# A change to a kernel

A Trainium2 kernel in raw Bass. Each change is traced through the code before it is run; then its result is given, and at the end why.

## The inputs

From the reference program:

~~~python
kernel_name = 'mk_recurrent_d2_jaxref_r8_b9d7a4'
~~~

The reference program's inputs, by name, type and shape:

~~~text
L0_attn_x: float32 [2, 1024, 256]
L0_attn_Wq: float32 [2048, 256]
L0_attn_Wk: float32 [512, 256]
L0_attn_Wv: float32 [512, 256]
L0_attn_Wo: float32 [256, 2048]
L0_ffn_gate_weight: float32 [8, 256]
L0_ffn_gate_up_weights: float32 [8, 352, 256]
L0_ffn_down_weights: float32 [8, 256, 176]
L0_ffn_shared_gate_up: float32 [704, 256]
L0_ffn_shared_down: float32 [256, 352]
L1_attn_W_in: float32 [8224, 256]
L1_attn_W_out: float32 [256, 2048]
L1_attn_gamma: float32 [2048]
L1_attn_beta: float32 [2048]
L1_attn_D: float32 [32, 64]
L1_ffn_wq_gate: int32 [704, 256]
L1_ffn_s_gate: float32 [704]
L1_ffn_wq_up: int32 [704, 256]
L1_ffn_s_up: float32 [704]
L1_ffn_wq_down: int32 [256, 704]
L1_ffn_s_down: float32 [256]
~~~

## The kernel

This version passes the check below. Parts that the changes do not touch are left out, as marked.

~~~python
from contextlib import ExitStack
import numpy as np
import concourse.bass as bass
from concourse import mybir
P = 128
F32 = mybir.dt.float32
F32R = mybir.dt.float32r
I32 = mybir.dt.int32
ALU = mybir.AluOpType
ACT = mybir.ActivationFunctionType
AX = mybir.AxisListType
B = 2
T = 1024
DM = 256
KT = DM // P
NC = T // P
HALF = 512
INNER = 2048
NT = INNER // P
KVH, REP = 4, 4
ROT = REP + 1
# ... lines 22 to 25 left out
NF0 = 14
# ... lines 27 to 30 left out
NF1 = 6
NF = NF0 + NF1
FW = KT * 2 * P + DM
HP = 16
XZBC = 4 * P
YSLOTS = 3
# ... lines 37 to 39 left out
SH = 32
LN_EPS = 1e-5
# ... lines 42 to 50 stand in the diff
def split_ssm(b, h):
    return b * (PARTS * KVH + HP) + PARTS * KVH + h
def expert_rows(tile):
    f, rows = tile * P, []
    while f < tile * P + P:
        end = min((f // FE + 1) * FE, tile * P + P)
        rows.append((f // FE, f - tile * P, end - tile * P))
# ... lines 58 to 63 stand in the diff
    def done(self, n):
        return n + 1 + self.credit
    def free(self, n, depth):
        return n + 1 + self.credit - depth
def build(nc, a):
    with ExitStack() as ctx:
        events = {}
        def event(name, owner, credit=16):
            e = Event(ctx.enter_context(nc.semaphore(name)), credit)
            events.setdefault(owner, []).append(e)
            return e
        def sem(name):
            return ctx.enter_context(nc.semaphore(name))
        def fixed(name, shape, dt=F32):
            return ctx.enter_context(nc.sbuf_tensor(name, shape, dt))
        x_res = fixed("x_res", [P, NC, DM])
        gate = fixed("gate", [P, NC, DM])
        xnT = [fixed(f"xnT_{s}", [P, KT, T], F32R) for s in ("hi", "lo")]
        ident4 = fixed("ident4", [P, HALF])
        causal = fixed("causal", [P, P])
        earlier = fixed("earlier", [P, NE * NE])
        w_out = fixed("w_out", [P, NT, DM])
        w_raw = fixed("w_raw", [P, KT * QKV])
        s_dn = fixed("s_dn", [P, DM])
        s_gu = fixed("s_gu", [P, NF1, 2])
# ... lines 89 to 94 stand in the diff
        ln_sd = fixed("ln_sd", [P, NC, 1])
        ln_rs = fixed("ln_rs", [P, NC, 1])
        eps = fixed("eps", [P, 1])
# ... lines 98 to 109 left out
            def shared(name, shape, dt=F32):
                return made.enter_context(nc.sbuf_tensor(name, shape, dt))
            return made, shared
        done, shared = group()
        fw_raw = shared("fw_raw", [P, 2, FW])
        done.close()
        done, shared = group()
# ... lines 117 to 121 left out
        done, shared = group()
# ... lines 123 to 125 left out
        done, shared = group()
        yt = shared("yt", [P, HP, T])
        done.close()
        done, shared = group()
# ... lines 130 to 146 left out
        done, shared = group()
# ... lines 148 to 161 left out
        done, shared = group()
# ... lines 163 to 181 left out
        done, shared = group()
        dec_e = shared("dec_e", [SH, T])
        dec_t = shared("dec_t", [SH, T])
        dec_s = shared("dec_s", [SH, T])
        dec_p = shared("dec_p", [SH, T])
        dec_w = shared("dec_w", [SH, T])
# ... lines 188 to 198 stand in the diff
        shared("below", [P, (max(att_early_end, ssm_early_end, out0_end) - nc.sbuf_base) // 4])
        fw = [[shared(f"fw_{s}0", [P, FW], F32R) for s in ("hi", "lo")], fw1]
        done.close()
        done, shared = group()
# ... lines 203 to 207 left out
        ps = ctx.enter_context(nc.psum_tensor("ps", [P, 8, 512], F32))
# ... lines 209 to 214 left out
        w_out_in = sem("w_out_in")
# ... lines 216 to 222 left out
        own_dve, own_act, a_clear = sem("own_dve"), sem("own_act"), sem("att_state_clear")
        rin_step, in_step, s_prep = sem("den_step"), sem("inner_ln_step"), sem("dec_prefix_step")
# ... lines 225 to 229 left out
        ln_hi, ln_lo = event("ln_hi", "act"), event("ln_lo", "dve")
# ... lines 231 to 235 left out
        f_gu, f_silu, f_comb = event("f_gu", "pe"), event("f_silu", "act"), event("f_comb", "pool")
        f_hid, f_hi, f_lo = event("f_hid", "dve"), event("f_hi", "act"), event("f_lo", "dve")
        f_dn, f_sum = event("f_dn", "pe"), event("f_sum", "dve")
# ... lines 239 to 243 left out
        a_nd, a_out = event("a_nd", "pe"), event("a_out", "act")
        s_loga, s_dec = event("s_loga", "pe"), event("s_dec", "act")
# ... lines 246 to 249 left out
        s_pz, s_z = event("s_pz", "pe"), event("s_z", "act")
        s_sc, s_mt, s_up, s_st = event("s_sc", "pe"), event("s_mt", "dve"), event("s_up", "pe"), event("s_st", "dve")
# ... lines 252 to 258 stand in the diff
        p_shift, p_base, p_gate = event("p_shift", "act"), event("p_base", "pool"), event("p_gate", "act")
        p_sg, p_res = event("p_sg", "dve"), event("p_res", "dve")
# ... lines 261 to 265 left out
        def end_phase(eng, b, phase):
            eng.drain().then_inc(phase_end, 1)
            eng.wait_ge(phase_end, 4 * (b * PHASES + phase + 1))
        block = ctx.enter_context(nc.Block())
        @block.sync
        def _(sp):
# ... lines 272 to 287 left out
            for b in range(0, B):
# ... lines 289 to 315 left out
                sp.dma_start(dec_dram[1], dec_p[:]).then_inc(dec_out, 16)
                sp.wait_ge(suffix_step, SUFFIX * (b + 1))
                sp.dma_start(dec_dram[2], dec_w[:]).then_inc(dec_out, 16)
                sp.wait_ge(dec_out, 48 * (b + 1))
                for h in range(HP):
                    n = b * HP + h
# ... lines 322 to 328 stand in the diff
                        toks = slice(hf * HALF, (hf + 1) * HALF)
                        sp.wait_ge(s_scan.sem, s_scan.done(2 * u - 1))
                        sp.dma_start(dec[:], dec_dram[0, 2 * h:2 * h + 2, toks].partition_broadcast(P)).then_inc(dec_in, 16)
                        sp.wait_ge(s_bw.sem, s_bw.done(u - 1))
# ... lines 333 to 346 left out
        def _(pool):
# ... lines 348 to 351 left out
            for b in range(0, B):
                def weights_lo(k, part):
                    n = b * NF + k
                    cols, hi, lo = ((slice(0, KT * 2 * P), f_wgh, f_wgl), (slice(KT * 2 * P, FW), f_wdh, f_wdl))[part]
# ... lines 356 to 382 left out
                def att_rotate(n, hf, r):
                    step, k = (2 * n + hf) * ROT + r, (hf * ROT + r) % 2
# ... lines 385 to 401 left out
                att_rotate(b * KVH, 1, 0)
# ... lines 403 to 410 stand in the diff
                    pool.wait_ge(f_hid.sem, f_hid.done(2 * (b * NF + NF0)))
                    nc.gpsimd.memset(w[:, :, P - 1:P], 1.0)
                    nc.gpsimd.tensor_copy(w[:, :, 0:P - 1], dec_t[:].rearrange("p (c t) -> p c t", t=P)[:, :, 1:P]).then_inc(suffix_step, 1)
                    for k in range(SUFFIX - 1):
                        reach = 1 << k
                        pool.wait_ge(f_hid.sem, f_hid.done(2 * (b * NF + NF0) + 1 + k))
# ... lines 417 to 443 left out
                for c in range(NC):
                    n = b * NC + c
                    pool.wait_ge(p_shift.sem, p_shift.done(n))
                    nc.gpsimd.tensor_tensor(shift[:, c % 2, :], shift[:, c % 2, :], affine[:, 1, :], ALU.add).then_inc(p_base.sem, 1)
                    pool.wait_ge(p_base.sem, p_base.done(3 * n))
# ... lines 449 to 455 stand in the diff
            def three_passes(out, left, right):
                steps = [(k, l, r) for k in range(KT) for l, r in SPLITS]
# ... lines 458 to 476 stand in the diff
                                      lambda r, kk: xnT[r][:, kk, hf * HALF:(hf + 1) * HALF])
# ... lines 478 to 484 stand in the diff
                pe.wait_ge(f_hi.sem, f_hi.done(u))
                pe.wait_ge(f_lo.sem, f_lo.done(u))
                for j in range(4):
                    c = 4 * hf + j
                    for x, (l, r) in enumerate(SPLITS):
                        mm = nc.tensor.matmul(ps[:, 4 + c // 2, (c % 2) * DM:(c % 2 + 1) * DM], hidT[l][0:rows, hf, j * P:(j + 1) * P],
                                              fw[k % 2][r][0:rows, KT * 2 * P:FW], start=(first and x == 0 and c % 2 == 0),
# ... lines 492 to 520 stand in the diff
                    pe.wait_ge(affine_sum, 2 * NT)
                    pe.wait_ge(s_mt.sem, s_mt.done(2 * last + 1))
# ... lines 523 to 525 left out
                pe.wait_ge(s_btok.sem, s_btok.done(last))
# ... lines 527 to 553 left out
                            mm.then_inc(p_stat.sem, 1)
# ... lines 555 to 561 stand in the diff
                                      lambda r, k: xnT[r][:, k, hf * HALF:(hf + 1) * HALF])
# ... lines 563 to 680 left out
                att_head(KVH - 1, True)
# ... lines 682 to 700 stand in the diff
                def project(bank, part, u):
                    hf, w = u % 2, u // 2 % 2
                    return three_passes(ps[:, bank, :], lambda l, k: w_in[w][l][:, k, part * P:(part + 1) * P],
                                        lambda r, k: xnT[r][:, k, hf * HALF:(hf + 1) * HALF])
                def turn(bank, src):
                    for j in range(4):
                        mm = nc.tensor.transpose(ps[:, bank, j * P:(j + 1) * P], src[:, j * P:(j + 1) * P], ident4[:, 0:P])
                    return mm
# ... lines 709 to 759 left out
                def unit_from_states(u):
                    pe.wait_ge(s_cp.sem, s_cp.done(u))
                    for j in range(4):
# ... lines 763 to 766 left out
                        mm = nc.tensor.matmul(ps[:, 6, j * P:(j + 1) * P], ssm_state[:, c - 1, :], cTp[:, j * P:(j + 1) * P], start=False, stop=True,
                                              skip_group_check=True)
# ... lines 769 to 797 left out
                unit_updates(u)
# ... lines 799 to 805 stand in the diff
            def split_hi(hi, raw):
                nc.scalar.activation(hi, raw, ACT.Copy).then_inc(w_hi.sem, 1)
# ... lines 808 to 869 stand in the diff
                        act.wait_ge(s_pz.sem, s_pz.done(2 * HP * (b + 1) - 1))
                    nc.scalar.activation(wo[0][:, t, :], w_out[:, t, :], ACT.Copy).then_inc(p_wh.sem, 1)
                def y_hi(hf, t):
                    n = (2 * b + hf) * NT + t
                    act.wait_ge(p_mm.sem, p_mm.done(n - YSLOTS))
                    act.wait_ge(s_out.sem, s_out.done(2 * (b * HP + t) + hf))
                    nc.scalar.activation(ys[0][:, n % YSLOTS, :], yt[:, t, hf * HALF:(hf + 1) * HALF], ACT.Copy,
                                         scale=gamma_beta[:, t, 0:1]).then_inc(p_yh.sem, 1)
# ... lines 878 to 889 left out
                last = 2 * HP * (b + 1) - 1
# ... lines 891 to 914 left out
            nc.scalar.activation(w_dec[0][:].rearrange("p k c -> p (k c)"), gate[:, 1, :], ACT.Copy).then_inc(init_step, 1)
            for b in range(0, B):
# ... lines 917 to 923 stand in the diff
                end_phase(act, b, 0)
                act.wait_ge(rt_mm.sem, rt_mm.done(b))
                nc.scalar.activation(rt_T[:].rearrange("p (h t) -> p h t", h=2), ps[0:NE, 2:4, :], ACT.Copy).then_inc(rt_copy.sem, 1)
                silu(b, 0, 0)
                act.wait_ge(rt_dve.sem, rt_dve.done(b * 9 + 2))
                nc.scalar.activation(rt_l[:], rt_l[:], ACT.Exp).then_inc(rt_exp.sem, 1)
# ... lines 930 to 955 left out
                def rope_act(n, hf, r):
                    step, k = (2 * n + hf) * ROT + r, (hf * ROT + r) % 2
# ... lines 958 to 1021 left out
                    att_head(i, False)
# ... lines 1023 to 1033 stand in the diff
                    split_hi(w_in[w][0][:], w_raw[:, 0:KT * XZBC].rearrange("p (k c) -> p k c", k=KT))
# ... lines 1035 to 1047 stand in the diff
                    act.wait_ge(s_px.sem, s_px.done(u))
                    act.wait_ge(s_yg.sem, s_yg.done(u - 2))
                    nc.scalar.activation(xT[:, u % 2, :], ps[:, 2, :], ACT.Copy).then_inc(s_x.sem, 1)
# ... lines 1051 to 1102 left out
                btok_copy(u0)
# ... lines 1104 to 1110 stand in the diff
            def chunk(t, c):
                return t[:, bass.ds(c, 1), :].rearrange("p a d -> p (a d)")
            def ln_stats(n, c, slot, before):
                dve.wait_ge(ln_var.sem, ln_var.done(before))
                nc.vector.bn_stats(ln_st[:, slot, :], chunk(x_res, c)).then_inc(ln_stat.sem, 1)
            def ln_variance(n, slot, before):
                dve.wait_ge(ln_stat.sem, ln_stat.done(n))
                dve.wait_ge(ln_xn.sem, ln_xn.done(before))
                nc.vector.bn_aggr(ln_mv[:, slot, :], ln_st[:, slot, :]).then_inc(ln_var.sem, 1)
            def ln_root(n, slot):
                dve.wait_ge(ln_std.sem, ln_std.done(n))
                nc.vector.reciprocal(ln_rs[:, slot, :], ln_sd[:, slot, :]).then_inc(ln_rstd.sem, 1)
            def ln_norm(n, c, slot, s):
                dve.wait_ge(ln_rstd.sem, ln_rstd.done(n))
# ... lines 1125 to 1146 stand in the diff
                    ins = nc.vector.scalar_tensor_tensor(hidT[1][0:rows, hf, :], hid[0:rows, hf, :], scale, hidT[0][0:rows, hf, :],
                                                         ALU.mult, ALU.subtract)
                ins.then_inc(f_lo.sem, 1)
            def weights_lo1(b, k, part):
                n = b * NF + NF0 + k
                cols, hi, lo = ((slice(0, KT * 2 * P), f_wgh, f_wgl), (slice(KT * 2 * P, FW), f_wdh, f_wdl))[part]
                dve.wait_ge(hi.sem, hi.done(n))
                nc.vector.scalar_tensor_tensor(fw[k % 2][1][:, cols], fw_raw[:, k % 2, cols].bitcast(I32), ZERO_POINT, fw[k % 2][0][:, cols],
                                               ALU.subtract, ALU.subtract).then_inc(lo.sem, 1)
            def ffn0_unit(b, u):
                k, hf = u // 2, u % 2
                n = 2 * (b * NF + k) + hf
                if k < SHARED_TILES:
                    hidden(b, k, hf, f_silu, n)
# ... lines 1161 to 1194 stand in the diff
                        dve.wait_ge(s_sc.sem, s_sc.done(2 * HP * (b + 1) - 1))
                    dve.wait_ge(p_wh.sem, p_wh.done(b * NT + t))
                    nc.vector.tensor_tensor(wo[1][:, t, :], w_out[:, t, :], wo[0][:, t, :], ALU.subtract).then_inc(p_wl.sem, 1)
                def y_low(hf, t):
                    n = (2 * b + hf) * NT + t
                    dve.wait_ge(p_yh.sem, p_yh.done(n))
                    dve.wait_ge(p_mm.sem, p_mm.done(n - YSLOTS))
                    nc.vector.scalar_tensor_tensor(ys[1][:, n % YSLOTS, :], yt[:, t, hf * HALF:(hf + 1) * HALF], gamma_beta[:, t, 0:1],
                                                   ys[0][:, n % YSLOTS, :], ALU.mult, ALU.subtract).then_inc(p_yl.sem, 1)
                def step(k, ins):
                    ins.then_inc(in_step, 1)
                    dve.wait_ge(in_step, 6 * b + k)
# ... lines 1207 to 1218 left out
                def add_gated(c):
                    n = b * NC + c
                    dve.wait_ge(p_mm.sem, p_mm.done((2 * b + c // 4) * NT + NT - 1))
                    dve.wait_ge(p_gate.sem, p_gate.done(n))
                    dve.wait_ge(p_res.sem, p_res.done(n - 2))
                    nc.vector.tensor_tensor(sg1[:, c % 2], ps[:, c, 0:DM], chunk(gate, c), ALU.mult).then_inc(p_sg.sem, 1)
                    dve.wait_ge(p_sg.sem, p_sg.done(n))
                    dve.wait_ge(p_base.sem, p_base.done(3 * n + 2))
                    nc.vector.tensor_tensor(chunk(x_res, c), sg1[:, c % 2], chunk(x_res, c), ALU.add).then_inc(p_res.sem, 1)
# ... lines 1228 to 1248 left out
            for b in range(0, B):
                n0 = b * 2 * NC
# ... lines 1251 to 1256 left out
                ln_variance(n0 + NC - 1, NC - 1, n0 - 1)
                for c in range(NC):
# ... lines 1259 to 1267 stand in the diff
                def routed(k, ins):
# ... lines 1269 to 1322 left out
                def att_next_state(n, c):
# ... lines 1324 to 1331 left out
                    nc.vector.tensor_tensor(nxt, ps[:, 6, 0:P + 1], att_state[:, c % 2, :], ALU.add).then_inc(a_st.sem, 1)
                def att_head(i, last):
                    n = b * KVH + i
                    for hf in range(2):
# ... lines 1336 to 1341 stand in the diff
                        att_next_state(n, c)
# ... lines 1343 to 1360 left out
                        if q_ahead:
# ... lines 1362 to 1367 stand in the diff
                    feature(b * KVH, 0, r - 1)
                feature(b * KVH, 0, REP)
# ... lines 1370 to 1372 left out
                for i in range(0, KVH - 1):
# ... lines 1374 to 1398 stand in the diff
                    dve.wait_ge(s_dec.sem, s_dec.done(b))
# ... lines 1400 to 1432 left out
                def unit_states(u):
                    dve.wait_ge(s_up.sem, s_up.done(u))
                    dve.wait_ge(s_y.sem, s_y.done(u - 2))
                    for j in range(4 - u % 2):
# ... lines 1437 to 1439 left out
                        for h in range(2):
# ... lines 1441 to 1444 left out
                            else:
                                ins = nc.vector.scalar_tensor_tensor(ssm_state[q, c, q], ssm_state[q, c - 1, q], pdec[q, (c + 1) * P - 1:(c + 1) * P],
# ... lines 1447 to 1467 left out
                def affine_sums(t):
                    if t == 0:
                        dve.wait_ge(w_out_in, 16 * 2)
                    for x in range(2):
                        if t == 0:
                            ins = nc.vector.tensor_scalar(affine[:, x, :], w_out[:, t, :], gamma_beta[:, t, x:x + 1], None, ALU.mult)
                        else:
                            dve.wait_ge(affine_sum, 2 * t - 1 + x)
                            ins = nc.vector.scalar_tensor_tensor(affine[:, x, :], w_out[:, t, :], gamma_beta[:, t, x:x + 1], affine[:, x, :],
                                                                 ALU.mult, ALU.add)
                        ins.then_inc(affine_sum, 1)
# ... lines 1479 to 1485 stand in the diff
                    if u in (4, 5):
# ... lines 1487 to 1489 left out
                for hf in range(2):
                    dve.wait_ge(f_dn.sem, f_dn.done(2 * (b * NF + NF - 1) + hf))
                    for x in range(2 * hf, 2 * hf + 2):
                        ins = nc.vector.tensor_tensor(gate[:, 2 * x:2 * x + 2, :], ps[:, 4 + x, :].rearrange("p (c d) -> p c d", c=2),
# ... lines 1494 to 1498 left out
                decayed_scores(u0, 1)
# ... lines 1500 to 1506 stand in the diff
        return np.ascontiguousarray(w.T).reshape(-1, P, w.shape[0]).transpose(1, 0, 2)
# ... lines 1508 to 1541 left out
    g["ident4"] = np.tile(eye, (1, HALF // P))
# ... lines 1543 to 1560 left out
~~~

## The check

Each version is built for the chip and then run in the instruction-level simulator with its race detector on. The run must end, and the outputs must be finite and agree with the reference within bounds. A version can fail by a data race, a semaphore race, a deadlock, NaN or inf, wrong values, a read of memory that it has not written, or a refusal by the build. The simulator fills memory that was never written with NaN and refuses most reads of bytes that still belong to an earlier tile.

## Change 1, to the kernel above

~~~diff
--- before.py
+++ after.py
@@ -42,9 +42,10 @@
 DEN_EPS = 1e-6
 ZERO_POINT = 128.0
 SPLITS = ((0, 0), (0, 1), (1, 0))
-PHASES = 5
+PHASES = 4
 CONSTS = 9
 RAWS = KVH + HP
+EARLY_NORM = 6
 PARTS = 3
 def split_qkv(b, i, part):
     return b * (PARTS * KVH + HP) + PARTS * i + part
@@ -58,6 +59,14 @@
         f = end
     return rows
 COMB_LOADS = [sum(len(expert_rows(t)) for t in range(k, EXPERT_TILES, 2)) for k in range(2)]
+def unit(b, k, hf):
+    u = 2 * (b * NF + k) + hf
+    return u + {(NF0, 1): 1, (NF0 + 1, 0): -1}.get((k, hf), 0)
+def before(b, k, hf):
+    return unit(b, k - 1, hf) if k > 0 else unit(b, k, hf) - 2
+def ffn1(x):
+    return NF0 + FFN1_ORDER[x][0], FFN1_ORDER[x][1]
+FFN1_ORDER = [(0, 0), (1, 0), (0, 1), (1, 1)] + [(k, hf) for k in range(2, NF1) for hf in range(2)]
 class Event:
     def __init__(self, sem, credit):
         self.sem, self.credit = sem, credit
@@ -89,6 +98,7 @@
         router = [fixed(f"router_{s}", [P, KT, NE], F32R) for s in ("hi", "lo")]
         w_dec = [fixed(f"w_dec_{s}", [P, KT, P], F32R) for s in ("hi", "lo")]
         den = fixed("den", [P, NC, KVH * REP])
+        rin = fixed("rin", [P, NC, KVH * REP])
         ssm_state = fixed("ssm_state", [P, STATES, P])
         ln_st = fixed("ln_st", [P, NC, 6])
         ln_mv = fixed("ln_mv", [P, NC, 2])
@@ -188,11 +198,9 @@
         done.close()
         done, shared = group()
         xn = shared("xn", [P, 2, DM])
-        yn = shared("yn", [P, 2, INNER])
-        yT = shared("yT", [P, 2, NT, P])
         sg = shared("sg", [P, 2, DM])
-        rin = shared("rin", [P, 2, NT])
-        rin2 = shared("rin2", [P, 2, NT])
+        wa = [shared(f"wa_{s}", [P, NT, DM], F32R) for s in ("hi", "lo")]
+        yTs = [shared(f"yTs_{s}", [P, YSLOTS, HALF], F32R) for s in ("hi", "lo")]
         out0_end = nc.sbuf_base
         done.close()
         done, shared = group()
@@ -252,7 +260,8 @@
         s_i = event("s_i", "pe")
         s_y, s_yg, s_out = event("s_y", "pe"), event("s_yg", "dve"), event("s_out", "pool")
         s_sq, s_acc = event("s_sq", "act"), event("s_acc", "pool")
-        o_yn, o_tr, o_yT = event("o_yn", "dve"), event("o_tr", "pe"), event("o_yT", "act")
+        o_yn, o_tr = event("o_yn", "pool"), event("o_tr", "pe")
+        o_wh, o_wl, o_yh, o_yl = event("o_wh", "act"), event("o_wl", "dve"), event("o_yh", "act"), event("o_yl", "dve")
         o_mm, o_sg, o_res = event("o_mm", "pe"), event("o_sg", "dve"), event("o_res", "dve")
         p_wh, p_wl, p_yh, p_yl = event("p_wh", "act"), event("p_wl", "dve"), event("p_yh", "act"), event("p_yl", "dve")
         p_mm, p_stat, p_var, p_std, p_nm = event("p_mm", "pe"), event("p_stat", "pe"), event("p_var", "dve"), event("p_std", "act"), event("p_nm", "dve")
@@ -322,7 +331,7 @@
                     if h > 0:
                         weights(split_ssm(b, h), a["w_in"][h], KT * XZBC)
                     if h == 2:
-                        sp.wait_ge(o_mm.sem, o_mm.done(b * NC + NC - 1))
+                        sp.wait_ge(o_wl.sem, o_wl.done(b * NT + NT - 1))
                         sp.dma_start(w_out[:], a["w_out"]).then_inc(w_out_in, 16)
                     for hf in range(2):
                         u = 2 * n + hf
@@ -403,8 +412,16 @@
                 for i in range(0, KVH - 1):
                     att_head(i, False)
                 att_head(KVH - 1, True)
+                def normalised(n):
+                    hf, t = n // NT - 2 * b, n % NT
+                    pool.wait_ge(rin_step, 4 * b + (2 if t < (KVH - 1) * REP else 4))
+                    part = y[:, 4 * hf:4 * hf + 4, t * P:(t + 1) * P]
+                    nc.gpsimd.tensor_tensor(part, part, rin[:, 4 * hf:4 * hf + 4, t:t + 1].broadcast_to([P, 4, P]), ALU.mult).then_inc(o_yn.sem, 1)
+                for n in range(2 * b * NT, 2 * b * NT + EARLY_NORM):
+                    normalised(n)
                 end_phase(pool, b, 2)
-                end_phase(pool, b, 3)
+                for n in range(2 * b * NT + EARLY_NORM, 2 * (b + 1) * NT):
+                    normalised(n)
                 def decay_suffix():
                     w = dec_w[:].rearrange("p (c t) -> p c t", t=P)
                     pool.wait_ge(s_dec.sem, s_dec.done(b))
@@ -449,7 +466,7 @@
                     nc.gpsimd.tensor_tensor(shift[:, c % 2, :], shift[:, c % 2, :], gate[:, c, :], ALU.mult).then_inc(p_base.sem, 1)
                     pool.wait_ge(p_base.sem, p_base.done(3 * n + 1))
                     nc.gpsimd.tensor_tensor(x_res[:, c, :], shift[:, c % 2, :], x_res[:, c, :], ALU.add).then_inc(p_base.sem, 1)
-                end_phase(pool, b, 4)
+                end_phase(pool, b, 3)
         @block.tensor
         def _(pe):
             start(pe, "pe")
@@ -458,19 +475,18 @@
                 for j, (k, l, r) in enumerate(steps):
                     mm = nc.tensor.matmul(out, left(l, k), right(r, k), start=(j == 0), stop=(j == len(steps) - 1))
                 return mm
-            def ln_transposes(n, s):
+            def ln_transposes(n, s, bank):
                 pe.wait_ge(ln_xn.sem, ln_xn.done(n))
                 pe.wait_ge(ln_lo.sem, ln_lo.free(n, 2))
                 for k in range(KT):
-                    mm = nc.tensor.transpose(ps[:, 6 + s, k * P:(k + 1) * P], xn[:, s, k * P:(k + 1) * P], ident4[:, 0:P])
+                    mm = nc.tensor.transpose(ps[:, bank + s, k * P:(k + 1) * P], xn[:, s, k * P:(k + 1) * P], ident4[:, 0:P])
                 mm.then_inc(ln_tr.sem, 1)
             def gate_up(b, k, hf, together=False):
                 n = b * NF + k
-                u = 2 * n + hf
                 if hf == 0:
                     pe.wait_ge(f_wgh.sem, f_wgh.done(n))
                     pe.wait_ge(f_wgl.sem, f_wgl.done(n))
-                pe.wait_ge(f_hid.sem, f_hid.done(u - 2))
+                pe.wait_ge(f_hid.sem, f_hid.done(before(b, k, hf)))
                 for j in range(1 if together else 2):
                     mm = three_passes(ps[:, 2 * hf + j, :],
                                       lambda l, kk: fw[k % 2][l][:, (2 * kk + j) * P:(2 * kk + j + 1) * P],
@@ -478,7 +494,7 @@
                 mm.then_inc(f_gu.sem, 1)
             def down(b, k, hf, first, last, rows=P):
                 n = b * NF + k
-                u = 2 * n + hf
+                u = unit(b, k, hf)
                 if hf == 0:
                     pe.wait_ge(f_wdh.sem, f_wdh.done(n))
                     pe.wait_ge(f_wdl.sem, f_wdl.done(n))
@@ -492,29 +508,35 @@
                                               stop=(last and x == 2), skip_group_check=True)
                 mm.then_inc(f_dn.sem, 1)
             def out_proj0(b):
-                def turn(c, s):
-                    n = b * NC + c
-                    for q in range(4):
-                        pe.wait_ge(o_yn.sem, o_yn.done(4 * n + q))
-                        pe.wait_ge(o_yT.sem, o_yT.done(4 * n + q - 4))
-                        for t in range(4):
-                            mm = nc.tensor.transpose(ps[:, q, t * P:(t + 1) * P], yn[:, s, (4 * q + t) * P:(4 * q + t + 1) * P], ident4[:, 0:P])
-                        mm.then_inc(o_tr.sem, 1)
-                def project(c, s):
-                    n = b * NC + c
-                    pe.wait_ge(o_yT.sem, o_yT.done(4 * n + 3))
-                    pe.wait_ge(o_sg.sem, o_sg.done(n - 2))
-                    for t in range(NT):
-                        mm = nc.tensor.matmul(ps[:, 4 + s, 0:DM], yT[:, s, t, :], w_out[:, t, :], start=(t == 0), stop=(t == NT - 1))
+                def turn(n):
+                    hf, t = n // NT - 2 * b, n % NT
+                    pe.wait_ge(o_yn.sem, o_yn.done(n))
+                    pe.wait_ge(o_yl.sem, o_yl.done(n - 2))
+                    for j in range(4):
+                        mm = nc.tensor.transpose(ps[:, n % 2, j * P:(j + 1) * P], y[:, 4 * hf + j, t * P:(t + 1) * P], ident4[:, 0:P])
+                    mm.then_inc(o_tr.sem, 1)
+                def project(n):
+                    hf, t = n // NT - 2 * b, n % NT
+                    if hf == 0:
+                        pe.wait_ge(o_wh.sem, o_wh.done(b * NT + t))
+                        pe.wait_ge(o_wl.sem, o_wl.done(b * NT + t))
+                    pe.wait_ge(o_yh.sem, o_yh.done(n))
+                    pe.wait_ge(o_yl.sem, o_yl.done(n))
+                    for j in range(4):
+                        for x, (l, r) in enumerate(SPLITS):
+                            mm = nc.tensor.matmul(ps[:, 4 + 2 * hf + j // 2, (j % 2) * DM:(j % 2 + 1) * DM], yTs[l][:, n % YSLOTS, j * P:(j + 1) * P],
+                                                  wa[r][:, t, :], start=(t == 0 and x == 0 and j % 2 == 0), stop=(t == NT - 1 and x == 2),
+                                                  skip_group_check=True)
                     mm.then_inc(o_mm.sem, 1)
-                turn(0, 0)
-                for c in range(NC):
-                    if c + 1 < NC:
-                        turn(c + 1, (c + 1) % 2)
-                    project(c, c % 2)
-                    if c > 0:
-                        ln_transposes((b * 2 + 1) * NC + c - 1, (c - 1) % 2)
-                ln_transposes((b * 2 + 1) * NC + NC - 1, 1)
+                n0 = 2 * b * NT
+                turn(n0)
+                for n in range(n0, n0 + 2 * NT):
+                    if n + 1 < n0 + 2 * NT:
+                        turn(n + 1)
+                    project(n)
+                    t = n - n0 - NT
+                    if t >= 0 and t % 3 == 2 and t // 3 < 4:
+                        ln_transposes((b * 2 + 1) * NC + t // 3, t // 3 % 2, 2)
             def out_proj1(b):
                 last = 2 * HP * (b + 1) - 1
                 if b == 0:
@@ -555,7 +577,7 @@
             pe.wait_ge(consts_in, 16 * CONSTS)
             for b in range(0, B):
                 for c in range(NC):
-                    ln_transposes(b * 2 * NC + c, c % 2)
+                    ln_transposes(b * 2 * NC + c, c % 2, 6)
                 end_phase(pe, b, 0)
                 for hf in range(2):
                     mm = three_passes(ps[0:NE, 2 + hf, :], lambda l, k: router[l][:, k, :],
@@ -682,19 +704,37 @@
                 end_phase(pe, b, 2)
                 pe.wait_ge(w_out_in, 16 * (2 * b + 1))
                 out_proj0(b)
-                end_phase(pe, b, 3)
-                for hf in range(2):
-                    mm = three_passes(ps[:, 2 + hf, :], lambda l, k: w_dec[l][:, k, :],
-                                      lambda r, k: xnT[r][:, k, hf * HALF:(hf + 1) * HALF])
-                mm.then_inc(s_loga.sem, 1)
+                def decay(hf):
+                    for c in range(2 * (1 - hf), 4):
+                        pe.wait_ge(o_sg.sem, o_sg.done(b * NC + 4 + c))
+                    pe.wait_ge(ln_hi.sem, ln_hi.done((b * 2 + 1) * NC + 4 * hf + 3))
+                    pe.wait_ge(ln_lo.sem, ln_lo.done((b * 2 + 1) * NC + 4 * hf + 3))
+                    return three_passes(ps[:, 6 + hf, :], lambda l, k: w_dec[l][:, k, :],
+                                        lambda r, k: xnT[r][:, k, hf * HALF:(hf + 1) * HALF])
+                def ln_turned(c):
+                    ln_transposes((b * 2 + 1) * NC + c, c % 2, 2)
+                pe.wait_ge(o_yl.sem, o_yl.done(2 * (b + 1) * NT - 1))
+                pe.wait_ge(ln_hi.sem, ln_hi.done((b * 2 + 1) * NC + 3))
+                pe.wait_ge(ln_lo.sem, ln_lo.done((b * 2 + 1) * NC + 3))
                 gate_up(b, NF0, 0)
-                pe.wait_ge(s_dec.sem, s_dec.done(b))
-                gate_up(b, NF0, 1)
-                for u in range(2 * NF1):
-                    k = (u + 2) // 2
-                    if u + 2 < 2 * NF1:
-                        gate_up(b, NF0 + k, u % 2, together=(k == NF1 - 1))
-                    down(b, NF0 + u // 2, u % 2, u < 2, u >= 2 * NF1 - 2, rows=(64 if u >= 2 * NF1 - 2 else P))
+                ln_turned(4)
+                ln_turned(5)
+                gate_up(b, NF0 + 1, 0)
+                ln_turned(6)
+                ln_turned(7)
+                decay(0)
+                decay(1).then_inc(s_loga.sem, 1)
+                gate_up(b, *ffn1(2))
+                for x in range(2 * NF1):
+                    if 0 < x < 2 * NF1 - 2:
+                        gate_up(b, *ffn1(x + 2), together=(FFN1_ORDER[x + 2][0] == NF1 - 1))
+                    k, hf = FFN1_ORDER[x]
+                    if x == 2:
+                        pe.wait_ge(s_dec.sem, s_dec.done(b))
+                    if x == 0:
+                        for c in range(4):
+                            pe.wait_ge(o_sg.sem, o_sg.done(b * NC + c))
+                    down(b, NF0 + k, hf, k == 0, k == NF1 - 1, rows=(64 if k == NF1 - 1 else P))
                 def ssm_weights(h):
                     pe.wait_ge(w_hi.sem, w_hi.done(split_ssm(b, h)))
                     pe.wait_ge(w_split.sem, w_split.done(split_ssm(b, h)))
@@ -799,7 +839,7 @@
                 for u in range(2 * b * HP, 2 * (b + 1) * HP):
                     ssm_unit(u)
                 out_proj1(b)
-                end_phase(pe, b, 4)
+                end_phase(pe, b, 3)
         @block.scalar
         def _(act):
             start(act, "act")
@@ -808,62 +848,58 @@
             def ln_std_of(n, slot):
                 act.wait_ge(ln_var.sem, ln_var.done(n))
                 nc.scalar.activation(ln_sd[:, slot, :], ln_mv[:, slot, 1:2], ACT.Sqrt, bias=eps[:, 0:1]).then_inc(ln_std.sem, 1)
-            def ln_hi_of(n, c, s):
+            def ln_hi_of(n, c, s, bank):
                 act.wait_ge(ln_tr.sem, ln_tr.done(n))
-                nc.scalar.activation(xnT[0][:, :, bass.ds(c * P, P)], ps[:, 6 + s, 0:DM].rearrange("p (k c) -> p k c", k=KT),
+                nc.scalar.activation(xnT[0][:, :, bass.ds(c * P, P)], ps[:, bank + s, 0:DM].rearrange("p (k c) -> p k c", k=KT),
                                      ACT.Copy).then_inc(ln_hi.sem, 1)
             def silu(b, k, hf, scale=1.0, rows=P):
-                u = 2 * (b * NF + k) + hf
-                act.wait_ge(f_gu.sem, f_gu.done(u))
-                act.wait_ge(f_hid.sem, f_hid.done(u - 2))
+                act.wait_ge(f_gu.sem, f_gu.done(unit(b, k, hf)))
+                act.wait_ge(f_hid.sem, f_hid.done(before(b, k, hf)))
                 nc.scalar.activation(silu_g[0:rows, hf, :], ps[0:rows, 2 * hf, :], ACT.Silu, scale=scale).then_inc(f_silu.sem, 1)
             def hidden_hi(b, k, hf, scale=1.0, rows=P):
-                u = 2 * (b * NF + k) + hf
-                act.wait_ge(f_hid.sem, f_hid.done(u))
-                act.wait_ge(f_dn.sem, f_dn.done(u - 2))
+                act.wait_ge(f_hid.sem, f_hid.done(unit(b, k, hf)))
+                act.wait_ge(f_dn.sem, f_dn.done(before(b, k, hf)))
                 nc.scalar.activation(hidT[0][0:rows, hf, :], hid[0:rows, hf, :], ACT.Copy, scale=scale).then_inc(f_hi.sem, 1)
             def weights_hi(b, k, part, raw, bias=0.0):
                 n = b * NF + k
+                used = unit(b, k - 2, 1) if k > 1 else 2 * (n - 2) + 1
                 act.wait_ge(fw_in[k % 2], 16 * (n // 2 + 1))
                 if part == 0:
-                    act.wait_ge(f_gu.sem, f_gu.done(2 * (n - 2) + 1))
+                    act.wait_ge(f_gu.sem, f_gu.done(used))
                     nc.scalar.activation(fw[k % 2][0][:, 0:KT * 2 * P], raw[:, 0:KT * 2 * P], ACT.Copy, bias=bias).then_inc(f_wgh.sem, 1)
                 else:
-                    act.wait_ge(f_dn.sem, f_dn.done(2 * (n - 2) + 1))
+                    act.wait_ge(f_dn.sem, f_dn.done(used))
                     nc.scalar.activation(fw[k % 2][0][:, KT * 2 * P:FW], raw[:, KT * 2 * P:FW], ACT.Copy, bias=bias).then_inc(f_wdh.sem, 1)
             def weights_hi0(b, k, part):
                 weights_hi(b, k, part, fw_raw[:, k % 2, :])
             def weights_hi1(b, k, part):
                 weights_hi(b, NF0 + k, part, fw_raw[:, k % 2, :].bitcast(I32), -ZERO_POINT)
             def out_proj0(b):
-                def turned(c, s, between):
-                    n = b * NC + c
-                    act.wait_ge(o_mm.sem, o_mm.done(n - 2))
-                    for q in range(4):
-                        if q == 2:
-                            between()
-                        act.wait_ge(o_tr.sem, o_tr.done(4 * n + q))
-                        nc.scalar.activation(yT[:, s, 4 * q:4 * q + 4, :].rearrange("p t c -> p (t c)"), ps[:, q, :],
-                                             ACT.Copy).then_inc(o_yT.sem, 1)
-                def step(c, s, last=False):
-                    n1 = (b * 2 + 1) * NC + c - 1
-                    def root():
-                        if c > 0:
-                            ln_std_of(n1, 1 - s)
-                    if last:
-                        root()
-                    else:
-                        turned(c + 1, 1 - s, root)
-                    if c > 0:
-                        ln_hi_of(n1, c - 1, 1 - s)
-                turned(0, 0, lambda: None)
-                for c in range(NC - 1):
-                    step(c, c % 2)
-                weights_hi1(b, 0, 0)
-                weights_hi1(b, 0, 1)
-                step(NC - 1, 1, last=True)
-                ln_std_of((b * 2 + 1) * NC + NC - 1, 1)
-                ln_hi_of((b * 2 + 1) * NC + NC - 1, NC - 1, 1)
+                def w_hi_of(t):
+                    if t == 0:
+                        act.wait_ge(w_out_in, 16 * (2 * b + 1))
+                    nc.scalar.activation(wa[0][:, t, :], w_out[:, t, :], ACT.Copy).then_inc(o_wh.sem, 1)
+                def y_hi(n):
+                    act.wait_ge(o_tr.sem, o_tr.done(n))
+                    act.wait_ge(o_mm.sem, o_mm.done(n - YSLOTS))
+                    nc.scalar.activation(yTs[0][:, n % YSLOTS, :], ps[:, n % 2, :], ACT.Copy).then_inc(o_yh.sem, 1)
+                n0, n1 = 2 * b * NT, (b * 2 + 1) * NC
+                for n in range(n0, n0 + 2 * NT):
+                    t = n - n0 - NT
+                    if t < 0:
+                        w_hi_of(n - n0)
+                    y_hi(n)
+                    if 0 <= t < 12 and t % 3 == 0:
+                        ln_std_of(n1 + t // 3, t // 3 % 2)
+                    if 3 <= t < 15 and t % 3 == 0:
+                        ln_hi_of(n1 + t // 3 - 1, t // 3 - 1, (t // 3 - 1) % 2, 2)
+                    if t in (1, 2, 4, 5):
+                        weights_hi1(b, *{1: (0, 0), 2: (0, 1), 4: (1, 0), 5: (1, 1)}[t])
+                for c in range(4, NC + 2):
+                    if c < NC:
+                        ln_std_of(n1 + c, c % 2)
+                    if c >= 6:
+                        ln_hi_of(n1 + c - 2, c - 2, c % 2, 2)
             def out_proj1(b, z_silu, y_square):
                 def w_hi_of(t):
                     if t == 0:
@@ -917,7 +953,7 @@
                 for c in range(NC):
                     ln_std_of(b * 2 * NC + c, c)
                 for c in range(NC):
-                    ln_hi_of(b * 2 * NC + c, c, c % 2)
+                    ln_hi_of(b * 2 * NC + c, c, c % 2, 6)
                     if c == 0:
                         weights_hi0(b, 0, 0)
                         weights_hi0(b, 0, 1)
@@ -1023,11 +1059,11 @@
                 att_head(KVH - 1, True)
                 end_phase(act, b, 2)
                 out_proj0(b)
-                end_phase(act, b, 3)
-                act.wait_ge(s_loga.sem, s_loga.done(b))
-                nc.scalar.activation(dec_e[:].rearrange("p (h c) -> p h c", h=2), ps[0:SH, 2:4, :], ACT.Exp).then_inc(own_act, 1)
-                act.wait_ge(own_act, b + 1)
-                nc.scalar.activation(dec_t[:], dec_e[:], ACT.Exp, scale=-1.0).then_inc(s_dec.sem, 1)
+                def decay():
+                    act.wait_ge(s_loga.sem, s_loga.done(b))
+                    nc.scalar.activation(dec_e[:].rearrange("p (h c) -> p h c", h=2), ps[0:SH, 6:8, :], ACT.Exp).then_inc(own_act, 1)
+                    act.wait_ge(own_act, b + 1)
+                    nc.scalar.activation(dec_t[:], dec_e[:], ACT.Exp, scale=-1.0).then_inc(s_dec.sem, 1)
                 def ssm_prep(h, w):
                     act.wait_ge(w_raw_in, 16 * (b * RAWS + KVH + h + 1))
                     act.wait_ge(s_pz.sem, s_pz.done(2 * (b * HP + h - 1) - 1))
@@ -1035,13 +1071,14 @@
                 def first_pair():
                     act.wait_ge(dec_out, 48 * (b + 1))
                     ssm_prep(0, 0)
-                for u in range(2 * NF1):
-                    k, hf = u // 2, u % 2
+                for x, (k, hf) in enumerate(FFN1_ORDER):
                     rows = 64 if k == NF1 - 1 else P
+                    if x == 2:
+                        decay()
                     silu(b, NF0 + k, hf, s_gu[0:rows, k, 0:1], rows)
                     hidden_hi(b, NF0 + k, hf, s_gu[0:rows, k, 1:2], rows)
-                    if k + 1 < NF1:
-                        weights_hi1(b, k + 1, hf)
+                    if x > 1 and x // 2 + 1 < NF1:
+                        weights_hi1(b, x // 2 + 1, x % 2)
                     if k == NF1 - 1 and hf == 0:
                         first_pair()
                 def x_copy(u):
@@ -1104,7 +1141,7 @@
                 for u in range(u0, u0 + 2 * HP):
                     ssm_unit(u)
                 out_proj1(b, z_silu, y_square)
-                end_phase(act, b, 4)
+                end_phase(act, b, 3)
         @block.vector
         def _(dve):
             start(dve, "dve")
@@ -1125,22 +1162,20 @@
                 dve.wait_ge(ln_tr.sem, ln_tr.done(n - 2))
                 nc.vector.tensor_scalar(xn[:, s, :], chunk(x_res, c), ln_mv[:, slot, 0:1], ln_rs[:, slot, :],
                                         ALU.subtract, ALU.mult).then_inc(ln_xn.sem, 1)
-            def ln_low(n, c, s):
+            def ln_low(n, c, s, bank):
                 dve.wait_ge(ln_hi.sem, ln_hi.done(n))
-                nc.vector.tensor_tensor(xnT[1][:, :, bass.ds(c * P, P)], ps[:, 6 + s, 0:DM].rearrange("p (k c) -> p k c", k=KT),
+                nc.vector.tensor_tensor(xnT[1][:, :, bass.ds(c * P, P)], ps[:, bank + s, 0:DM].rearrange("p (k c) -> p k c", k=KT),
                                         xnT[0][:, :, bass.ds(c * P, P)], ALU.subtract).then_inc(ln_lo.sem, 1)
             def hidden(b, k, hf, source, step, together=False):
-                u = 2 * (b * NF + k) + hf
                 rows = 64 if together else P
                 dve.wait_ge(source.sem, source.done(step))
-                dve.wait_ge(f_hi.sem, f_hi.done(u - 2))
-                dve.wait_ge(f_lo.sem, f_lo.done(u - 2))
+                dve.wait_ge(f_hi.sem, f_hi.done(before(b, k, hf)))
+                dve.wait_ge(f_lo.sem, f_lo.done(before(b, k, hf)))
                 up = ps[64:P, 2 * hf, :] if together else ps[:, 2 * hf + 1, :]
                 nc.vector.tensor_tensor(hid[0:rows, hf, :], up, silu_g[0:rows, hf, :], ALU.mult).then_inc(f_hid.sem, 1)
             def hidden_lo(b, k, hf, scale=None, rows=P):
-                u = 2 * (b * NF + k) + hf
-                dve.wait_ge(f_hi.sem, f_hi.done(u))
-                dve.wait_ge(f_dn.sem, f_dn.done(u - 2))
+                dve.wait_ge(f_hi.sem, f_hi.done(unit(b, k, hf)))
+                dve.wait_ge(f_dn.sem, f_dn.done(before(b, k, hf)))
                 if scale is None:
                     ins = nc.vector.tensor_tensor(hidT[1][0:rows, hf, :], hid[0:rows, hf, :], hidT[0][0:rows, hf, :], ALU.subtract)
                 else:
@@ -1161,34 +1196,53 @@
                 else:
                     hidden(b, k, hf, f_comb, 2 * (b * EXPERT_TILES + k - SHARED_TILES) + hf)
                 hidden_lo(b, k, hf)
-            def out_proj0(b, divided):
-                def add_gated(c, s):
+            def out_proj0(b):
+                def w_low(t):
+                    dve.wait_ge(o_wh.sem, o_wh.done(b * NT + t))
+                    nc.vector.tensor_tensor(wa[1][:, t, :], w_out[:, t, :], wa[0][:, t, :], ALU.subtract).then_inc(o_wl.sem, 1)
+                def y_low(n):
+                    dve.wait_ge(o_yh.sem, o_yh.done(n))
+                    dve.wait_ge(o_mm.sem, o_mm.done(n - YSLOTS))
+                    nc.vector.tensor_tensor(yTs[1][:, n % YSLOTS, :], ps[:, n % 2, :], yTs[0][:, n % YSLOTS, :], ALU.subtract).then_inc(o_yl.sem, 1)
+                def add_gated(c):
                     n = b * NC + c
-                    dve.wait_ge(o_mm.sem, o_mm.done(n))
+                    dve.wait_ge(o_mm.sem, o_mm.done((2 * b + c // 4) * NT + NT - 1))
                     dve.wait_ge(o_res.sem, o_res.done(n - 2))
-                    nc.vector.tensor_tensor(sg[:, s], ps[:, 4 + s, 0:DM], chunk(gate, c), ALU.mult).then_inc(o_sg.sem, 1)
+                    nc.vector.tensor_tensor(sg[:, c % 2], ps[:, 4 + c // 2, (c % 2) * DM:(c % 2 + 1) * DM], chunk(gate, c), ALU.mult).then_inc(o_sg.sem, 1)
                     dve.wait_ge(o_sg.sem, o_sg.done(n))
-                    nc.vector.tensor_tensor(chunk(x_res, c), sg[:, s], chunk(x_res, c), ALU.add).then_inc(o_res.sem, 1)
-                def step(c, s):
-                    n1 = (b * 2 + 1) * NC + c
-                    if c + 2 < NC:
-                        divided(c + 2, s)
-                    add_gated(c, s)
-                    dve.wait_ge(o_res.sem, o_res.done(b * NC + c))
-                    ln_stats(n1, c, s, n1 - 2)
-                    ln_variance(n1, s, n1 - 2)
-                    if c > 0:
-                        ln_low(n1 - 1, c - 1, 1 - s)
-                    ln_root(n1, s)
-                    ln_norm(n1, c, s, s)
-                for c in range(2):
-                    divided(c, c)
-                for c in range(NC - 1):
-                    step(c, c % 2)
-                weights_lo1(b, 0, 0)
-                weights_lo1(b, 0, 1)
-                step(NC - 1, 1)
-                ln_low((b * 2 + 1) * NC + NC - 1, NC - 1, 1)
+                    nc.vector.tensor_tensor(chunk(x_res, c), sg[:, c % 2], chunk(x_res, c), ALU.add).then_inc(o_res.sem, 1)
+                    dve.wait_ge(o_res.sem, o_res.done(n))
+                    ln_stats(n1 + c, c, c % 2, n1 + c - 2)
+                    ln_variance(n1 + c, c % 2, n1 + c - 2)
+                def normal(c):
+                    ln_root(n1 + c, c % 2)
+                    ln_norm(n1 + c, c, c % 2, c % 2)
+                n0, n1 = 2 * b * NT, (b * 2 + 1) * NC
+                for n in range(n0, n0 + 2 * NT):
+                    t = n - n0 - NT
+                    if t < 0:
+                        w_low(n - n0)
+                    y_low(n)
+                    if 0 <= t < 12 and t % 3 == 0:
+                        add_gated(t // 3)
+                    if 0 <= t < 12 and t % 3 == 1:
+                        normal(t // 3)
+                    if 3 <= t < 15 and t % 3 == 0:
+                        ln_low(n1 + t // 3 - 1, t // 3 - 1, (t // 3 - 1) % 2, 2)
+                    if t in (2, 5, 8, 11):
+                        weights_lo1(b, *{2: (0, 0), 5: (0, 1), 8: (1, 0), 11: (1, 1)}[t])
+                add_gated(4)
+                add_gated(5)
+                normal(4)
+                add_gated(6)
+                normal(5)
+                ln_low(n1 + 4, 4, 0, 2)
+                add_gated(7)
+                normal(6)
+                ln_low(n1 + 5, 5, 1, 2)
+                normal(7)
+                ln_low(n1 + 6, 6, 0, 2)
+                ln_low(n1 + 7, 7, 1, 2)
             def out_proj1(b, add_skip):
                 def w_low(t):
                     if t == 0:
@@ -1259,9 +1313,9 @@
                     ln_root(n0 + c, c)
                     ln_norm(n0 + c, c, c, c % 2)
                     if c > 1:
-                        ln_low(n0 + c - 2, c - 2, c % 2)
+                        ln_low(n0 + c - 2, c - 2, c % 2, 6)
                 for c in (NC - 2, NC - 1):
-                    ln_low(n0 + c, c, c % 2)
+                    ln_low(n0 + c, c, c % 2, 6)
                 end_phase(dve, b, 0)
                 hidden(b, 0, 0, f_silu, 2 * b * NF)
                 r0 = b * 9
@@ -1336,6 +1390,8 @@
                         q_ahead, kv_ahead = not last or hf == 0, not last
                         nxt = (n + hf, 1 - hf)
                         c = 4 * hf
+                        if last and hf == 1:
+                            reciprocals(0, (KVH - 1) * REP, 0)
                         mask(n, c + 1)
                         if q_ahead:
                             rope_mul(*nxt, 1)
@@ -1362,6 +1418,11 @@
                             mask(n + hf, (c + 4) % NC)
                         if kv_ahead:
                             feature(n + 1, hf, 0)
+                def reciprocals(h0, h1, step):
+                    dve.wait_ge(a_out.sem, a_out.done((b * KVH + h1 // REP - 1) * NC + NC - 1))
+                    nc.vector.tensor_scalar(rin[:, :, h0:h1], den[:, :, h0:h1], DEN_EPS, None, ALU.add).then_inc(rin_step, 1)
+                    dve.wait_ge(rin_step, 4 * b + 2 * step + 1)
+                    nc.vector.reciprocal(rin[:, :, h0:h1], rin[:, :, h0:h1]).then_inc(rin_step, 1)
                 rope_mul(b * KVH, 0, 0)
                 for r in range(1, ROT):
                     rope_mul(b * KVH, 0, r)
@@ -1374,25 +1435,13 @@
                     att_head(i, False)
                 att_head(KVH - 1, True)
                 end_phase(dve, b, 2)
-                def divided(c, s):
-                    n = b * NC + c
-                    dve.wait_ge(o_yn.sem, o_yn.done(4 * n - 5))
-                    nc.vector.tensor_scalar(rin[:, s, :], chunk(den, c), DEN_EPS, None, ALU.add).then_inc(rin_step, 1)
-                    dve.wait_ge(rin_step, 2 * (b * NC + c) + 1)
-                    nc.vector.reciprocal(rin2[:, s, :], rin[:, s, :]).then_inc(rin_step, 1)
-                    dve.wait_ge(rin_step, 2 * (b * NC + c) + 2)
-                    dve.wait_ge(o_tr.sem, o_tr.done(4 * n - 5))
-                    for q in range(4):
-                        nc.vector.tensor_tensor(yn[:, s, q * HALF:(q + 1) * HALF].rearrange("p (h e) -> p h e", e=P),
-                                                chunk(y, c)[:, q * HALF:(q + 1) * HALF].rearrange("p (h e) -> p h e", e=P),
-                                                rin2[:, s, 4 * q:4 * q + 4].unsqueeze(2).broadcast_to([P, 4, P]), ALU.mult).then_inc(o_yn.sem, 1)
-                out_proj0(b, divided)
-                end_phase(dve, b, 3)
+                reciprocals((KVH - 1) * REP, KVH * REP, 1)
+                out_proj0(b)
                 def ffn1_unit(u):
-                    k, hf = u // 2, u % 2
+                    k, hf = FFN1_ORDER[u]
                     last = k == NF1 - 1
                     rows = 64 if last else P
-                    hidden(b, NF0 + k, hf, f_silu, 2 * (b * NF + NF0 + k) + hf, together=last)
+                    hidden(b, NF0 + k, hf, f_silu, unit(b, NF0 + k, hf), together=last)
                     hidden_lo(b, NF0 + k, hf, s_gu[0:rows, k, 1:2], rows)
                 def prefix_starts():
                     starts = dec_t[:].rearrange("p (c t) -> p c t", t=P)[:, :, 0:1]
@@ -1479,7 +1528,7 @@
                 u0 = 2 * b * HP
                 for u in range(2 * NF1):
                     ffn1_unit(u)
-                    if u // 2 + 1 < NF1:
+                    if u > 1 and u // 2 + 1 < NF1:
                         weights_lo1(b, u // 2 + 1, u % 2)
                     if u == 3:
                         prefix_starts()
@@ -1500,7 +1549,7 @@
                 for u in range(u0, u0 + 2 * HP):
                     ssm_unit(u)
                 out_proj1(b, add_skip)
-                end_phase(dve, b, 4)
+                end_phase(dve, b, 3)
 def launch_arrays(inputs):
     f = {k: np.asarray(v) for k, v in inputs.items()}
     def rows_to_k(w):
~~~

### Trace

1. Hunks in diff order.
 - Constants: `PHASES` 5 to 4, `EARLY_NORM = 6`; helpers `unit`, `before`, `ffn1`, `FFN1_ORDER`.
 - SBUF: `rin` becomes fixed; the out0 group drops `yn`, `yT`, `rin`, `rin2` and gains `wa` (hi/lo) and `yTs` (hi/lo, 3 slots).
 - Events: `o_yn` moves to Pool; `o_wh`, `o_wl`, `o_yh`, `o_yl` are new and `o_yT` goes.
 - SP: the `w_out` reload waits on `o_wl`.
 - Pool: `normalised(n)` scales `y` in place, six calls before `end_phase(pool, b, 2)` and 26 after it.
 - PE: `ln_transposes` takes a bank; `gate_up` and `down` use `unit`/`before`; `out_proj0` uses banks 0,1 for turns and 4..7 for sums; the FFN1 prologue is rewritten and mixes `ln_turned`, `gate_up` and `decay` (banks 6,7).
 - ACT: `silu`, `hidden_hi`, `weights_hi`, `out_proj0`, `decay` and the FFN1 order.
 - DVE: `ln_low`, `hidden`, `hidden_lo`, `out_proj0`, `reciprocals`, `ffn1_unit`.
 - Phase 3 barriers are removed; the last phase is renumbered 3.

2. Numbering. For b=0, `unit` gives (14,0)=28, (15,0)=28+2-1=29, (14,1)=29+1=30, (15,1)=31, (16,0)=32. This matches `FFN1_ORDER`. `before`: (14,0) gives unit(13,0)=26; (15,0) gives 28; (14,1) gives 27; (16,0) gives 29; (16,1) gives 31. Each is the previous user of the same hf slot. The numbering is consistent.

3. `rin`. Step 0: DVE waits for `a_out` of head group 2 at its last chunk, increments `rin_step` to 4b+1, waits 4b+1, and increments to 4b+2. Step 1 goes to 4b+3, waits 4b+3, then 4b+4. Pool waits 4b+2 for t<12 and 4b+4 otherwise. All four increments come from one engine and each consumer waits a reached value, so column ranges 0..11 and 12..15 are written before they are read.

4. `out_proj0` turns. `turn(n)` writes bank n%2 after `o_yl.done(n - 2)`. `y_hi(n)` waits `o_tr.done(n)`; `y_low(n)` waits `o_yh.done(n)` and reads the same bank. Could PE write a bank that DVE still reads? Bank n%2 is rewritten by turn n+2, which waits o_yl of n. DVE follows ACT through `o_yh`. The bank is serialised.

5. `yTs` slots. Slot n%3 is written after `o_mm.done(n - YSLOTS)`, and `project(n)` waits `o_yh` and `o_yl` of n. At n=3, slot 0 waits for project 0. Weights `wa` are waited at hf==0 for every t, and hf==1 reuses them. Nothing is open here.

6. Banks 4..7. For hf=0 PE fills 4,5, for hf=1 6,7. `add_gated(0)` at t=0 waits `o_mm.done((2 * b + 0) * NT + NT - 1)`, the last product of hf=0, after which PE writes only 6,7. The Trainium skill's PSUM page says a zero region is the whole 2 KiB bank, so `start` only at j%2==0 lets the second column half overwrite through its clear bits. The two halves share one clear properly.

7. LN in the first half. At t=0 DVE runs `add_gated(0)`, ACT then `ln_std_of(n1+0)`; at t=1 DVE `normal(0)`; at t=2 PE `ln_transposes(..0, 0, 2)`; at t=3 ACT `ln_hi_of`, DVE `ln_low`. The last pass is t=9 add_gated(3), t=10 normal(3), t=11 transpose 3, t=12 hi and low of 3. Each wait looks back to something already issued on the other queue, so ln_lo of chunk 3 is reached.

8. Weights. ACT runs `weights_hi1` for k=0 at t=1,2 and for k=1 at t=4,5; DVE runs the low parts at t=2,5 and 8,11. `used` for k=14 is unit(12,1) and for k=15 unit(13,1), both in FFN0. Thus f_wgh and f_wgl of n=14 and n=15 are reached before the LN tail.

9. PE prologue after `out_proj0`, b=0. `gate_up(b, NF0, 0)` waits f_hid of unit 26, which is FFN0, and passes. `ln_turned(4)` needs ln_xn of 4 and `ln_lo.free(n, 2)`, that is ln_lo of 2; it passes. `ln_turned(5)` needs ln_xn of 5 and ln_lo of 3; it passes. Next on the queue is `gate_up(b, NF0 + 1, 0)`, with `pe.wait_ge(f_hid.sem, f_hid.done(before(b, k, hf)))` = done(28), that is 29+credit. Who raises f_hid to the 29th unit?

10. f_hid is raised only by `hidden` on DVE. FFN0 supplies units 0..27 (14 tiles by 2). Unit 28 is `hidden(b, NF0 + 0, 0, ...)` inside `ffn1_unit(0)`. Its calls stand in `for u in range(2 * NF1): ffn1_unit(u)`, after `out_proj0(b)` on DVE. The printed `out_proj0` has no call of `hidden`.

11. Does DVE leave `out_proj0` first? Its tail is add_gated(4), add_gated(5), normal(4), add_gated(6), normal(5), ln_low 4, add_gated(7), normal(6), ln_low 5, normal(7), `ln_low(n1 + 6, 6, 0, 2)`, `ln_low(n1 + 7, 7, 1, 2)`. normal(6) waits ln_tr of 4 and normal(7) ln_tr of 5, both done in step 9. `ln_low(n1 + 6...)` waits `ln_hi.done(n1 + 6)`.

12. ln_hi of 6 comes from ACT's tail at c=8, `ln_hi_of(n1 + 6, 6, 0, 2)`, which waits `ln_tr.done(n1 + 6)`. That is raised by PE's `ln_turned(6)`, which stands after `gate_up(b, NF0 + 1, 0)` in PE's queue. The circle is PE at f_hid 28, DVE at ln_hi 6, ACT at ln_tr 6, back to PE.

13. Could credit or another path open it? `done(n)` returns `n + 1 + self.credit`, so the initial credit cancels. The pool's wait `f_hid.done(2 * (b * NF + NF0))` names the same unit 28 as the first FFN1 one, which confirms the count. ACT's `silu(b, NF0, 0)`, which feeds unit 28 through f_silu, also follows ACT's `out_proj0`, so both producers are parked. Waits execute in order on each engine's stream, so nothing later can pass.

14. Remaining places. `decay` writes banks 6,7 after `o_sg` waits for chunks 4..7, and `down` for hf=1 waits s_dec at x==2; it lies past the stop. The out0 group grows by about 12 KiB, from `yn`+`yT` (32 KiB) and small `rin`s to `wa` (32 KiB) and `yTs` (12 KiB); the neighbouring groups are left out, so the total cannot be formed.

15. Weighing. Up to the LN tail every access traced is ordered. The three-engine circle in steps 9 to 12 does not depend on timing and is met in the first batch. A space refusal or a race through a left-out overlay is only possible, not shown. The forecast is a hang in the first batch's FFN1 prologue.

Verdict before the run: it deadlocks (chance of passing: 3 in 100).

### Result

The version deadlocked.

~~~text
DeadlockException: Deadlock detected!
simulate(): machine quiescent with 33 timeline(s) still parked — deadlock:
  core 0 I-1198: parked on SemWait { wait: SyncWait { sync_type: semaphore, id: 181, ant_name: Some("s_dec"), wait_mode: sem_ge_imm, wait_value: Some(17), wait_reg: None }, receive_overhead_ns: 8 }
  core 0 I-14961: parked on SemWait { wait: SyncWait { sync_type: semaphore, id: 142, ant_name: Some("ln_tr"), wait_mode: sem_ge_imm, wait_value: Some(31), wait_reg: None }, receive_overhead_ns: 8 }
  core 0 I-171: parked on SemWait { wait: SyncWait { sync_type: semaphore, id: 153, ant_name: Some("f_wgl"), wait_mode: sem_ge_imm, wait_value: Some(33), wait_reg: None }, receive_overhead_ns: 0 }
  core 0 I-18979: parked on SemWait { wait: SyncWait { sync_type: semaphore, id: 143, ant_name: Some("ln_hi"), wait_mode: sem_ge_imm, wait_value: Some(31), wait_reg: None }, receive_overhead_ns: 7 }
  core 0 I-4788: parked on SemWait { wait: SyncWait { sync_type: semaphore, id: 159, ant_name: Some("f_hid"), wait_mode: sem_ge_imm, wait_value: Some(45), wait_reg: None }, receive_overhead_ns: 29 }
[cut]
~~~

## Trying a fix

Steps 9 to 12 found it. With credit 16, `f_hid` 45 is unit 28, and `ln_hi` 31 and `ln_tr` 31 are both LN 14, chunk 6. The message is cut. `ln_turned(6)` and `ln_turned(7)` must precede `gate_up(b, NF0 + 1, 0)`; that keeps the FFN1 order.

~~~diff
--- before.py
+++ after.py
@@ -720,7 +720,7 @@
                 ln_turned(4)
                 ln_turned(5)
-                gate_up(b, NF0 + 1, 0)
                 ln_turned(6)
                 ln_turned(7)
+                gate_up(b, NF0 + 1, 0)
                 decay(0)
                 decay(1).then_inc(s_loga.sem, 1)
~~~

Chunks 6 and 7 need only `ln_xn` of 6 and 7 and `ln_lo` of 4 and 5, which DVE reaches without unit 28. ACT and DVE then leave `out_proj0` and raise `f_hid` 45. Banks 2 and 3 stay guarded by `ln_lo`, and no count or space changes. The later FFN1 waits close when followed in `FFN1_ORDER`. A race through a left-out overlay, hidden until now, is the main risk. Chance of passing: 84 in 100.

The patched version passed the check.

The pass confirms that the circle was the only fault the check meets, in both batches; the patched version was not run on a chip. The patch cures it and gives up placing `gate_up(b, NF0 + 1, 0)` between the transposes of chunks 5 and 6. "must precede" in the cause is too strong: issuing unit 28's `silu` and `hidden` ahead of the tail's blocking waits is another place to mend.

## Why change 1 failed

The deciding rule is in the code: each engine's waits stand ahead of its own later work. The page "Trainium Architecture — The Big Picture" of the Trainium skill gives each engine its own instruction stream, synchronised only by semaphores, so a chip would hang too. Before the change, `end_phase(pe, b, 3)` stood between the last `ln_transposes` and the first `gate_up` of FFN1, so no transpose of that layer norm was queued behind an FFN1 wait of its own batch.

The trace in hindsight. The forecast was right, and steps 9 to 12 decided it. Step 6 is false in "after which PE writes only 6,7": PE also writes turns into banks 0,1 and transposes into 2,3; only the projection sums are limited to 6,7, so its conclusion for banks 4,5 stands. Step 13's recount of credit is confirmed. Step 14 left the space total open; the run reached simulation, so no build refusal occurred. The patched version's pass shows that no race through a left-out overlay, which step 15 kept as possible, was met.

To carry over. When the next stage's work is interleaved with the previous stage's tail on one queue, as can happen when a barrier is removed, check for each wait there that its producer on another engine does not stand behind a wait that needs, directly or through further engines, work queued behind the first wait.
